# A change to a kernel

A Trainium2 kernel in raw Bass. Each change is traced through the code before it is run; then its result is given, and at the end why.

## The kernel

This version passes the check below. Parts that the changes do not touch are left out, as marked.

~~~python
import concourse.bass as bass
from concourse import mybir
from contextlib import ExitStack
def build(nc, B, T, HID, H, F, NE, TOPK,
          x, x_t, wq_t, wkv_t, wo_t, rope_cos, rope_sin, gate_w, expert_bias, w_all,
          c_expert, c_token, c_tile, c_tri, out):
    f32, f32r, bf16, i32 = mybir.dt.float32, mybir.dt.float32r, mybir.dt.bfloat16, mybir.dt.int32
    ALU, ACT, AX = mybir.AluOpType, mybir.ActivationFunctionType, mybir.AxisListType
    ds = bass.ds
    P, PLOG = 128, 7
    N = B * T
    D = HID // H
    KC = HID // P
    HG = P // D
    NG = H // HG
    CH = 512
    NCH = N // CH
    QT = T // P
# ... lines 19 to 21 left out
    FP = F // KC
    W3, W2, WW = KC * F, 2 * KC * F, 2 * KC * F + KC * HID
    SCALE = float(D) ** -0.5
# ... lines 25 to 28 left out
    VW = 2 * D + 1
    SR = 3 * D
    assert NSPLIT * SPLIT == (NE + 1) * WW
    def dram(name, shape, dt):
        return nc.dram_tensor(name, shape, dt).ap()
    q_dram = dram("q_dram", (2, NG, HG, D, N), f32)
    k_dram = dram("k_dram", (SR + 1, N), f32)
    v_dram = dram("v_dram", (P, NT, VW), f32)
# ... lines 37 to 43 left out
    def sem(stack, name):
        return stack.enter_context(nc.semaphore(name))
    def sb(stack, name, shape, dt=f32):
        return stack.enter_context(nc.sbuf_tensor(name, shape, dt))
    def wait_alone(eng, s, value):
        eng.wait_ge(s, value)
        eng.sem_inc(s_passed, 1)
    s_passed = sem(top, "s_passed")
    psum = top.enter_context(nc.psum_tensor("psum", [P, 8, 512], f32))
    ident = sb(top, "ident", [P, P])
    identb = sb(top, "identb", [P, P], bf16)
    mask_q = sb(top, "mask_q", [P, P], bf16)
    mask_k = sb(top, "mask_k", [P, HG, P], bf16)
    logits = sb(top, "logits", [P, NT, NE])
    pos = sb(top, "pos", [P, TOPK, NT], i32)
    def projections():
        with ExitStack() as st:
            xt = sb(st, "xt", [P, 2, KC, CH])
            xh = sb(st, "xh", [P, 2, KC, CH], f32r)
            xl = sb(st, "xl", [P, 2, KC, CH], f32r)
# ... lines 64 to 66 left out
            wq = sb(st, "wq", [P, KC, H, 2, D // 2])
            cos = sb(st, "cos", [P, H, D // 2])
            sin = sb(st, "sin", [P, H, D // 2])
            t1 = sb(st, "t1", [P, 2, H, D // 2])
            kst = sb(st, "kst", [SR + 1, 2, CH], f32r)
            vt = sb(st, "vt", [P, CH])
            vst = sb(st, "vst", [P, 2, CH // P, VW], f32r)
            qhi = sb(st, "qhi", [P, 2, CH], f32r)
            qlo = sb(st, "qlo", [P, 2, CH], f32r)
# ... lines 76 to 88 left out
            def _(sp):
# ... lines 90 to 94 left out
                for r in range(2):
                    sp.sem_inc(s_kv[r], 32)
                    sp.sem_inc(s_q[r], 32)
                with sp.Fori(0, NCH // 2) as i:
                    for r in range(2):
                        c = 2 * i + r
                        for g in range(NG):
                            sp.wait_ge(s_ev, UN * c + UN + 2 + g)
                            for part, src in ((0, qhi), (1, qlo)):
                                dst = q_dram[part, g].rearrange("j d n -> (j d) n")
                                sp.dma_start(dst[:, ds(c * CH, CH)], src[:, g % 2, :].bitcast(f32)
                                             ).then_inc(s_q[g % 2], 16)
                        sp.wait_ge(s_ev, UN * c + UN + UN)
                        sp.dma_start(k_dram[:, ds(c * CH, CH)], kst[:, r, :].bitcast(f32)).then_inc(s_kv[r], 16)
                        sp.dma_start(v_dram[:, ds(c * (CH // P), CH // P), :],
# ... lines 110 to 114 left out
            def _(pool):
                x_cols = x_t.rearrange("(c p) n -> p c n", p=P)
                def load(c, r):
                    wait_alone(pool, s_xl, c + 1)
                    pool.dma_start(xt[:, r, :, :], x_cols[:, :, ds(c * CH, CH)]).then_inc(s_x[r], 16)
                load(0, 0)
                load(1, 1)
                pool.memset(ident[:, :], 0.0).then_inc(s_init, 1)
                pool.memset(mask_q[:, :], 0.0).then_inc(s_init, 1)
# ... lines 124 to 126 left out
                pool.affine_select(out=ident[:, :], in_=ident[:, :], compare_op=ALU.not_equal, fill=1.0,
                                   base=0, pattern=[[-1, P]], channel_multiplier=1).then_inc(s_init, 1)
                pool.affine_select(out=mask_q[:, :], in_=mask_q[:, :], compare_op=ALU.is_ge, fill=MASKED,
                                   base=0, pattern=[[-1, P]], channel_multiplier=1).then_inc(s_init, 1)
                pool.affine_select(out=mask_k[:, :, :], in_=mask_k[:, :, :], compare_op=ALU.is_ge, fill=MASKED,
                                   base=0, pattern=[[0, HG], [1, P]], channel_multiplier=-1).then_inc(s_init, 1)
                pool.wait_ge(s_init, 7)
                pool.tensor_copy(identb[:, :], ident[:, :]).then_inc(s_init, 1)
# ... lines 135 to 140 left out
            def _(pe):
                pe.wait_ge(s_rot, 1)
                pe.wait_ge(s_init, 8)
                with pe.Fori(0, NCH // 2) as i:
                    for r in range(2):
                        c = 2 * i + r
                        pe.wait_ge(s_xl, c + 3)
                        for n in range(1 + NG):
                            pe.wait_ge(s_ev, UN * c + n + 1)
                            for k in range(KC):
                                for m, (a, b) in enumerate(((wh, xh), (wl, xh), (wh, xl))):
                                    mm = nc.tensor.matmul(psum[:, n, :], a[:, k, n * P:(n + 1) * P], b[:, r, k, :],
                                                          start=(k == 0 and m == 0), stop=(k == KC - 1 and m == 2))
                            mm.then_inc(s_mm, 1)
                        wait_alone(pe, s_vt, c + 1)
                        wait_alone(pe, s_ev, UN * c + UN)
                        for j in range(CH // P):
                            mm = nc.tensor.transpose(psum[:, NG + 1, j * D:(j + 1) * D],
                                                     vt[SR:P, j * P:(j + 1) * P], ident[SR:P, SR:P])
                        mm.then_inc(s_mm, 1)
# ... lines 161 to 167 left out
            def _(dve):
                dve.sem_inc(s_ev, UN)
                dve.sem_inc(s_xl, 2)
                dve.wait_ge(s_w, 48)
                turned = w[:, :, P:].rearrange("p c (h e d) -> p c h e d", e=2, d=D // 2)
                for k in range(KC):
                    a, b = wq[:, k, :, 0, :], wq[:, k, :, 1, :]
                    for half, (first, second, op) in enumerate(((cos, sin, ALU.subtract), (sin, cos, ALU.add))):
                        n = 2 * k + half
                        if n >= 1:
                            dve.wait_ge(s_step, 3 * n)
                        nc.vector.tensor_tensor(t1[:, 0], a, first[:, :, :], ALU.mult).then_inc(s_step, 1)
                        nc.vector.tensor_tensor(t1[:, 1], b, second[:, :, :], ALU.mult).then_inc(s_step, 1)
                        dve.wait_ge(s_step, 3 * n + 2)
                        nc.vector.tensor_tensor(turned[:, k, :, half, :], t1[:, 0], t1[:, 1], op).then_inc(s_step, 1)
# ... lines 183 to 188 left out
                nc.vector.memset(kst[SR:SR + 1, :, :].bitcast(f32), 1.0).then_inc(s_k, 1)
                nc.vector.memset(vst[:, :, :, D:D + 1].bitcast(f32), 1.0).then_inc(s_k, 1)
# ... lines 191 to 195 left out
                def chunk(c, i, r, prepare):
                    dve.wait_ge(s_kv[r], 32 * i + 32)
                    dve.wait_ge(s_mm, UN * c + MM0 + 1)
                    nc.vector.tensor_copy(kst[0:SR, r, :], psum[0:SR, 0, :]).then_inc(s_k, 1)
                    nc.vector.tensor_copy(vt[SR:P, :], psum[SR:P, 0, :]).then_inc(s_vt, 1)
                    dve.wait_ge(s_k, c + 3)
                    nc.vector.tensor_tensor(kst[2 * D:SR, r, :], psum[2 * D:SR, 0, :],
                                            kst[2 * D:SR, r, :].bitcast(f32), ALU.subtract).then_inc(s_ev, 1)
# ... lines 204 to 210 left out
                    v_turned = psum[:, NG + 1, 0:CH // P * D].rearrange("p (j d) -> p j d", d=D)
                    nc.vector.tensor_copy(vst[:, r, :, 0:D], v_turned).then_inc(s_vh, 1)
                    dve.wait_ge(s_vh, c + 1)
                    nc.vector.tensor_tensor(vst[:, r, :, D + 1:VW], v_turned, vst[:, r, :, 0:D].bitcast(f32),
# ... lines 215 to 218 left out
            def _(act):
# ... lines 220 to 230 left out
                act.sem_inc(s_mm, MM0)
                round_x(0, 0, 0)
                chunks(act, chunk)
    def attention():
        NQ = 2 * QT
        steps = [(Q, s, 2 * s, min(2, Q % QT + 1 - 2 * s)) for Q in range(NQ) for s in range((Q % QT + 2) // 2)]
        NS = len(steps)
        LAG = 3
# ... lines 239 to 256 stand in the diff
            for n, (Qn, _, _, nj) in enumerate(steps):
                side, shifts = [("shift", Q) for Q in shifts], []
                work, time = work + fixed[n], time + nj
                while todo and (first[todo[0][0]] - 3 <= n or n == NS - 2 or
                                (work < rate * time and todo[0][0] <= Qn + LOOK)):
                    Q, e = todo.pop(0)
                    side.append(e)
# ... lines 264 to 279 stand in the diff
        CUTS = 4
        with ExitStack() as st:
            qs = [sb(st, f"qs{r}", [SR + 1, HG, T], f32r) for r in range(2)]
            ks = [sb(st, f"ks{r}", [SR + 1, T], f32r) for r in range(2)]
            vs = [sb(st, f"vs{r}", [P, QT, VW], f32r) for r in range(2)]
            probs = sb(st, "probs", [P, 3, 2, HG * P])
            phi = sb(st, "phi", [P, RING, 2, HG * P], f32r)
            plo = sb(st, "plo", [P, RING, 2, HG * P], f32r)
            o_t = sb(st, "o_t", [VW, 2, HG * P])
            attn = [sb(st, f"attn{r}", [P, QT, HG, D]) for r in range(2)]
            mparts = sb(st, "mparts", [P, MR, HG, T // CH])
            mfull = sb(st, "mfull", [P, MR, HG])
            mrow = sb(st, "mrow", [HG, MR, P], f32r)
            raw = sb(st, "raw", [P, SPLIT])
            whi = sb(st, "whi", [P, SPLIT], f32r)
            wlo = sb(st, "wlo", [P, SPLIT], f32r)
            rden = sb(st, "rden", [P, 2, HG, 1])
            olo = sb(st, "olo", [P, 2, HG, D])
            osum = sb(st, "osum", [P, 2, HG, D])
            s_ld = [sem(st, f"s2_ld{r}") for r in range(2)]
# ... lines 300 to 306 stand in the diff
            score_bank = lambda n: 2 + 2 * (n % 2)
            out_bank = lambda Q: 6 + Q % 2
# ... lines 309 to 314 stand in the diff
                eng.wait_ge(s, (i + (1 if n >= 0 else 0)) * len(mine) + mine.index(m) + 1)
            @block.sync
            def _(sp):
                attn_rows = attn_dram.rearrange("(t p) n -> p t n", p=P)
                def load(i, r):
                    b, g = i // (NG // 2), 2 * (i % (NG // 2)) + r
                    sp.dma_start(ks[r][:, :].bitcast(f32), k_dram[:, ds(b * T, T)]).then_inc(s_ld[r], 16)
                    for row, part in ((0, 0), (D, 1), (2 * D, 0)):
                        src = q_dram[part].rearrange("g j d n -> d g j n")[:, ds(g, 1), :, ds(b * T, T)]
# ... lines 324 to 332 stand in the diff
                    r, q = tile_of(Q)
                    sp.wait_ge(s_read, number(i, more, ("shift", Q)) + 3)
                    sp.wait_ge(s_row, 16 * ((0 if i is None else i * NQ) + Q) + 16)
                    sp.dma_start(qs[r][SR:SR + 1, :, q * P:(q + 1) * P].bitcast(f32),
                                 mrow[:, Q % MR, :].bitcast(f32)).then_inc(s_row, 16)
                def round_(i, more):
                    for kind, Q, *_ in orders[more]:
# ... lines 340 to 346 stand in the diff
                sp.sem_inc(s_at[1], 16)
                sp.sem_inc(s_row, 16)
                load(0, 0)
                load(0, 1)
                for Q in range(TA):
                    shift_row(None, True, Q)
                with sp.Fori(0, ROUNDS - 1) as i:
                    round_(i, True)
                round_(ROUNDS - 1, False)
                for r in range(2):
                    sp.wait_ge(s_at[r], 16 + 16 * ROUNDS)
# ... lines 358 to 388 stand in the diff
                    r, q = tile_of(Q)
                    if s == 0:
                        pe.wait_ge(s_row, 16 * NQ * i + 16 * Q + 32)
                    pe.wait_ge(s_ex, i * NS + n + 1)
                    for jj in range(nj):
                        j = j0 + jj
                        o = psum[:, score_bank(n) + jj, :]
                        mm = nc.tensor.matmul(o, ks[r][:, j * P:(j + 1) * P], qs[r][:, :, q * P:(q + 1) * P],
                                              start=True, stop=(j != q))
                        if j == q:
                            mm = nc.tensor.matmul(o, identb[:, :], mask_k[:, :, :], start=False, stop=True)
                    mm.then_inc(s_sc, 1)
                def values(i, n):
                    Q, s, j0, nj = steps[n]
# ... lines 403 to 409 stand in the diff
                            mm = nc.tensor.matmul(psum[0:VW, out_bank(Q), :], vs[r][:, j, :], part[:, n % RING, jj, :],
                                                  start=(j == 0 and part is phi), stop=(j == q and part is plo))
                    mm.then_inc(s_pv, 1)
                def round_(i, more):
# ... lines 414 to 425 stand in the diff
                    for e in tail:
                        side(i, more, e)
                for e in prologue:
                    side(None, True, e)
                with pe.Fori(0, ROUNDS - 1) as i:
                    round_(i, True)
                round_(ROUNDS - 1, False)
            @block.scalar
# ... lines 434 to 440 stand in the diff
                    act.wait_ge(s_sc, i * NS + n + 1)
                    wait_lo(act, i, n - 3)
                    nc.scalar.activation(probs[:, n % 3, 0:nj, :], psum[:, score_bank(n):score_bank(n) + nj, :],
                                         ACT.Exp, scale=SCALE).then_inc(s_ex, 1)
                def round_probs(i, n):
                    nj = steps[n][3]
                    act.wait_ge(s_ex, i * NS + n + 3)
                    act.wait_ge(s_pv, i * NS + n + 1)
                    nc.scalar.activation(phi[:, n % RING, 0:nj, :], probs[:, n % 3, 0:nj, :], ACT.Copy
                                         ).then_inc(s_hi, 1)
# ... lines 451 to 457 stand in the diff
                        round_probs(i, n)
                        for Q in range(NQ):
                            if last_step[Q] + LAG + 1 == n:
                                copy_out(i, Q)
                    for Q in range(NQ):
# ... lines 463 to 469 left out
            def _(pool):
                pool.sem_inc(s_lop, len(by_pool))
                pool.sem_inc(s_ws, 2 * CUTS)
# ... lines 473 to 494 left out
                assert PIECES * len(stages) <= len(by_pool)
                gap = len(by_pool) // (PIECES * len(stages))
                with pool.Fori(0, ROUNDS) as i:
                    for m, n in enumerate(by_pool):
                        wait_alone(pool, s_hi, i * NS + n + 1)
                        rest_of_probs(nc.gpsimd, i, n, s_lop)
                        if m % gap == 0 and m // gap < PIECES * len(stages):
                            stages[m // gap % len(stages)](i * PIECES + m // gap // len(stages))
# ... lines 503 to 539 stand in the diff
                        rest_of_probs(nc.vector, i, n, s_lod)
                dve.sem_inc(s_read, 2)
                dve.sem_inc(s_lod, len(by_dve))
# ... lines 543 to 554 stand in the diff
                        side(i, more, e)
                for e in prologue:
                    side(None, True, e)
                with dve.Fori(0, ROUNDS - 1) as i:
                    round_(i, True)
                round_(ROUNDS - 1, False)
    def post_attention():
        with ExitStack() as st:
# ... lines 563 to 575 left out
            s_ld = [sem(st, f"s3_ld{r}") for r in range(2)]
# ... lines 577 to 583 left out
            def _(sp):
                sp.dma_start(wo[:, :, :], wo_t.rearrange("(c p) n -> p c n", p=P)).then_inc(s_w, 16)
                sp.dma_start(gw[:, :, :], gate_w.rearrange("(c p) n -> p c n", p=P)).then_inc(s_w, 16)
                def load(t, r):
                    sp.wait_ge(s_y, t + 1)
                    sp.dma_start(at[:, r, :], attn_dram[ds(t * P, P), :]).then_inc(s_ld[r], 16)
                    sp.dma_start(xs[:, r, :], x[ds(t * P, P), :]).then_inc(s_ld[r], 16)
                def store(t, r):
                    sp.wait_ge(s_x1, t + 1)
                    sp.dma_start(x1_dram[ds(t * P, P), :], x1[:, r, :]).then_inc(s_st[r], 16)
                sp.sem_inc(s_st[0], 16)
                sp.sem_inc(s_st[1], 16)
                load(0, 0)
                load(1, 1)
                with sp.Fori(0, NT // 2 - 1) as i:
                    for r in range(2):
                        load(2 * i + 2 + r, r)
                        store(2 * i + r, r)
                store(NT - 2, 0)
                store(NT - 1, 1)
# ... lines 604 to 606 left out
            def _(pe):
                def project(t, i, r):
                    pe.wait_ge(s_ld[r], 32 * i + 32)
                    pe.wait_ge(s_ac, t + 1)
                    for k in range(KC):
                        mm = nc.tensor.transpose(psum[:, 0, k * P:(k + 1) * P], at[:, r, k * P:(k + 1) * P], ident[:, :])
                    mm.then_inc(s_ta, 1)
                    pe.wait_ge(s_ac, t + 2)
                    pe.wait_ge(s_y, t + 2)
                    for k in range(KC):
                        mm = nc.tensor.matmul(psum[:, 1, :], att[:, r, k, :], wo[:, k, :],
                                              start=(k == 0), stop=(k == KC - 1))
                    mm.then_inc(s_pr, 1)
                def gate(t, i, r):
                    pe.wait_ge(s_x1, t + 1)
                    pe.wait_ge(s_xc, t + 1)
                    for k in range(KC):
                        mm = nc.tensor.transpose(psum[:, 2, k * P:(k + 1) * P], x1[:, r, k * P:(k + 1) * P], ident[:, :])
                    mm.then_inc(s_tx, 1)
                    pe.wait_ge(s_xc, t + 2)
                    pe.wait_ge(s_gc, t + 1)
                    for k in range(KC):
                        mm = nc.tensor.matmul(psum[:, 3, 0:NE], xt[:, r, k, :], gw[:, k, :],
                                              start=(k == 0), stop=(k == KC - 1))
                    mm.then_inc(s_g, 1)
# ... lines 632 to 642 left out
            def _(act):
# ... lines 644 to 654 left out
                act.sem_inc(s_ac, 1)
                act.sem_inc(s_xc, 1)
# ... lines 657 to 669 left out
            def _(dve):
                def norm(t, i, r):
                    dve.wait_ge(s_pr, t + 1)
                    nc.vector.tensor_tensor(y[:, r, :], psum[:, 1, :], xs[:, r, :], ALU.add).then_inc(s_y, 1)
# ... lines 674 to 678 left out
                    nc.vector.tensor_scalar(mv[:, r, 1:2], mv[:, r, 1:2], EPS, None, ALU.add).then_inc(s_var, 1)
                    dve.wait_ge(s_std, t + 1)
                    nc.vector.reciprocal(rstd[:, r:r + 1], std[:, r:r + 1]).then_inc(s_ln, 1)
                    dve.wait_ge(s_ln, 3 * t + 3)
                    dve.wait_ge(s_st[r], 16 * i + 16)
                    nc.vector.tensor_scalar(x1[:, r, :], y[:, r, :], mv[:, r, 0:1], rstd[:, r:r + 1],
                                            ALU.subtract, ALU.mult).then_inc(s_x1, 1)
# ... lines 686 to 689 left out
                dve.sem_inc(s_y, 2)
                dve.sem_inc(s_gc, 1)
# ... lines 692 to 700 left out
    def expert_tiles(st, name, n_tiles, shared, block, xin, ybuf, score_of, weights_of, s_ld, s_used, s_y, s_st,
# ... lines 702 to 709 left out
        s = {n: sem(st, f"{name}_{n}") for n in names}
        XB, UB, GB, HB, YB = 0, 1, 2, 3, 4
        out_done = s["dn"]
        @block.tensor
        def _(pe):
            def turn_x(t, i, r):
                pe.wait_ge(s_ld[r], 16 * i + 16)
                for k in range(KC):
                    mm = nc.tensor.transpose(psum[:, XB, k * P:(k + 1) * P], xin[:, r, k * P:(k + 1) * P], ident[:, :])
                mm.then_inc(s_used, 1)
            def up(t):
                w = weights_of(pe, t, True)
                pe.wait_ge(s["xlo"], t + 1)
                for bank, col in ((UB, 0), (GB, W3)):
                    for k in range(KC):
                        for n, (a, part) in enumerate(((xh, 0), (xh, 1), (xl, 0))):
                            mm = nc.tensor.matmul(psum[:, bank, 0:F], a[:, k, :], w(P, part, col + k * F, F),
                                                  start=(k == 0 and n == 0), stop=(k == KC - 1 and n == 2))
                mm.then_inc(s["up"], 1)
            def turn_h(t):
                pe.wait_ge(s["h"], t + 1)
                for k in range(KC):
                    mm = nc.tensor.transpose(psum[0:FP, HB, k * P:(k + 1) * P], h[:, k * FP:(k + 1) * FP], ident[:, :])
                mm.then_inc(s["th"], 1)
            def down(t, w):
                pe.wait_ge(s["hlo"], t + 1)
                pe.wait_ge(s_y, t + 1)
                for k in range(KC):
                    for n, (a, part) in enumerate(((hh, 0), (hh, 1), (hl, 0))):
                        mm = nc.tensor.matmul(psum[:, YB, :], a[:, k, :], w(FP, part, W2 + k * HID, HID),
                                              start=(k == 0 and n == 0), stop=(k == KC - 1 and n == 2))
                mm.then_inc(s["dn"], 1)
            pe.sem_inc(s["dn"], 1)
# ... lines 743 to 759 left out
        def _(act):
# ... lines 761 to 794 left out
        def _(dve):
            def gated(t):
                dve.wait_ge(s["silu"], t + 1)
                nc.vector.scalar_tensor_tensor(out=h[:, :], in0=psum[:, GB, 0:F], scalar=score_of(t), in1=gact[:, :],
                                               op0=ALU.mult, op1=ALU.mult).then_inc(s["h"], 1)
# ... lines 800 to 809 left out
            def add_residual(t, i, r):
# ... lines 811 to 814 left out
                nc.vector.tensor_tensor(ybuf[:, r, :], psum[:, YB, :], ybuf[:, r, :], ALU.add).then_inc(s_y, 1)
# ... lines 816 to 832 left out
    def experts():
        NK = NT * TOPK
        with ExitStack() as outer:
# ... lines 836 to 841 left out
            def routing():
                with ExitStack() as st:
# ... lines 844 to 863 left out
                    def _(sp):
# ... lines 865 to 870 left out
                    def _(act):
# ... lines 872 to 874 left out
                    def _(pe):
# ... lines 876 to 881 left out
                    def _(dve):
# ... lines 883 to 891 left out
                        then(v.reduce_max(row["mx"][:, :, 0], logits[:, :, :], axis=AX.X))
                        then(v.tensor_tensor(a["shifted"][:, :, :], logits[:, :, :],
                                             row["mx"][:, :, :].to_broadcast(TE), ALU.subtract))
                        dve.sem_inc(s_exp, 1)
                        dve.wait_ge(s_exp, 2)
                        then(v.reduce_sum(row["sum"][:, :, 0], a["expd"][:, :, :], axis=AX.X))
                        then(v.reciprocal(row["inv"][:, :, :], row["sum"][:, :, :]))
                        then(v.tensor_tensor(a["score"][:, :, :], a["expd"][:, :, :],
                                             row["inv"][:, :, :].to_broadcast(TE), ALU.mult))
                        dve.wait_ge(s_in, 80)
                        then(v.tensor_tensor(a["biased"][:, :, :], a["score"][:, :, :],
                                             ex["bias"][:, :, :].to_broadcast(TE), ALU.add))
                        entries = entry[:, :, :].rearrange("p (t k) e -> p t k e", k=TOPK)
                        for k, oh in enumerate(("oh0", "oh1")):
                            then(v.reduce_max(row["best"][:, :, 0], a["biased"][:, :, :], axis=AX.X))
                            then(v.tensor_tensor(a["eq"][:, :, :], a["biased"][:, :, :],
                                                 row["best"][:, :, :].to_broadcast(TE), ALU.is_equal))
                            then(v.scalar_tensor_tensor(out=a["cand"][:, :, :], in0=a["eq"][:, :, :],
                                                        scalar=-float(NE), in1=ex["iota"][:, :, :].to_broadcast(TE),
# ... lines 911 to 920 left out
                        dve.sem_inc(s_m, 1)
# ... lines 922 to 967 left out
            def shared_expert():
                with ExitStack() as st:
# ... lines 970 to 973 left out
                    s_ld = [sem(st, f"s5_ld{r}") for r in range(2)]
# ... lines 975 to 982 left out
                    def _(sp):
# ... lines 984 to 989 left out
                        def load(t, r):
                            sp.wait_ge(s_used, t + 1)
                            sp.dma_start(xin[:, r, :], x1_dram[ds(t * P, P), :]).then_inc(s_ld[r], 16)
# ... lines 993 to 995 left out
                        def store(t, r):
                            sp.wait_ge(s_y, t + 2)
                            sp.dma_start(y_dram[ds(t * P, P), :], ybuf[:, r, :]).then_inc(s_st[r], 16)
                        sp.sem_inc(s_st[0], 16)
                        sp.sem_inc(s_st[1], 16)
# ... lines 1001 to 1015 left out
                    def _(pool):
# ... lines 1017 to 1029 left out
                    def _(act):
                        act.sem_inc(s_used, 2)
                        act.sem_inc(s_y, 1)
                    @block.tensor
                    def _(pe):
                        pe.wait_ge(s_wl, 32)
                    expert_tiles(st, "e5", NT, True, block, xin, ybuf, lambda t: 1.0, weights_of,
                                 s_ld, s_used, s_y, s_st, residual=s_fill)
            def routed_experts():
                with ExitStack() as st:
# ... lines 1040 to 1042 left out
                    s_ld = [sem(st, f"s6_ld{r}") for r in range(2)]
# ... lines 1044 to 1053 left out
                    def _(act):
                        act.sem_inc(s_used, 2)
                        act.sem_inc(s_y, 1)
# ... lines 1057 to 1060 left out
                    def _(pool):
                        with pool.Fori(0, RT // 2) as i:
                            for r in range(2):
# ... lines 1064 to 1067 left out
                                pool.indirect_dma_start(xin[:, r, :], None, x1_dram,
                                                        bass.IndirectOffsetOnAxis(ap=idx[:, r:r + 1], axis=0)
                                                        ).then_inc(s_ld[r], 16)
                    @block.sync
                    def _(sp):
                        sp.sem_inc(s_st[0], 16)
                        sp.sem_inc(s_st[1], 16)
# ... lines 1075 to 1085 left out
                        def store(t, r):
                            sp.wait_ge(s_y, t + 2)
                            sp.dma_start(r_dram[ds(t * P, P), :], ybuf[:, r, :]).then_inc(s_st[r], 16)
# ... lines 1089 to 1102 left out
    def combine():
        with ExitStack() as st:
# ... lines 1105 to 1113 left out
            s_ld = [sem(st, f"s7_ld{r}") for r in range(2)]
# ... lines 1115 to 1120 left out
            def _(sp):
                with sp.Fori(0, NT // 2) as i:
                    for r in range(2):
                        t = 2 * i + r
                        sp.wait_ge(s_o, t + 1)
                        sp.dma_start(ys[:, r, :], y_dram[ds(t * P, P), :]).then_inc(s_ld[r], 16)
            @block.scalar
            def _(act):
                act.sem_inc(s_st[0], 16)
                act.sem_inc(s_st[1], 16)
                act.sem_inc(s_o, 2)
# ... lines 1132 to 1141 left out
            def _(pool):
# ... lines 1143 to 1154 left out
            def _(dve):
                v = nc.vector
                LN = 5
                with dve.Fori(0, NT // 2) as i:
                    for r in range(2):
                        t = 2 * i + r
                        dve.wait_ge(s_ld[r], 16 * i + 16)
                        dve.wait_ge(s_gt[r], 32 * i + 32)
                        v.tensor_tensor(g0[:, r, :], g0[:, r, :], g1[:, r, :], ALU.add).then_inc(s_ln, 1)
                        dve.wait_ge(s_ln, LN * t + 1)
                        v.tensor_tensor(ys[:, r, :], ys[:, r, :], g0[:, r, :], ALU.add).then_inc(s_ln, 1)
# ... lines 1166 to 1170 left out
                        v.tensor_scalar(mv[:, 1:2], mv[:, 1:2], EPS, None, ALU.add).then_inc(s_var, 1)
                        dve.wait_ge(s_std, t + 1)
                        v.reciprocal(rstd[:, :], std[:, :]).then_inc(s_ln, 1)
                        dve.wait_ge(s_ln, LN * t + 5)
                        dve.wait_ge(s_st[r], 16 * i + 16)
                        v.tensor_scalar(o[:, r, :], ys[:, r, :], mv[:, 0:1], rstd[:, :],
                                        ALU.subtract, ALU.mult).then_inc(s_o, 1)
# ... lines 1178 to 1183 left out
def kernel(**inputs):
# ... lines 1185 to 1190 left out
    B, T, HID = x.shape
    D = a["attn_Wk"].shape[0]
    H = HID // D
    NE, _, F = a["ffn_w1"].shape
    TOPK, P = 2, 128
# ... lines 1196 to 1198 left out
    FP = F // KC
    order = np.concatenate([np.arange(0, D, 2), np.arange(1, D, 2)])
    heads = (np.arange(H)[:, None] * D + order[None, :]).reshape(-1)
    half = D // 2
# ... lines 1203 to 1238 left out
~~~

## The check

Each version is built for the chip and then run in the instruction-level simulator with its race detector on. The run must end, and the outputs must be finite and agree with the reference within bounds. A version can fail by a data race, a semaphore race, a deadlock, NaN or inf, wrong values, a read of memory that it has not written, or a refusal by the build. The simulator fills memory that was never written with NaN and refuses most reads of bytes that still belong to an earlier tile.

## Change 1, to the kernel above

~~~diff
--- before.py
+++ after.py
@@ -239,18 +239,23 @@
         RING = 4
         last_step = {t[0]: n for n, t in enumerate(steps)}
         MR = 8
-        TA = 4
+        TA = 3
         LOOK = min(MR - 2, QT // 2)
         by_pool = [n for n in range(NS) if n % 3 == 2]
         by_dve = [n for n in range(NS) if n % 3 != 2]
+        chunk_width = lambda Q, c: min(CH, Q % QT * P + P - c * CH)
         turn_step = {Q: n + LAG + 2 for Q, n in last_step.items()}
         def max_events(Q):
-            return [("max", Q, h, c) for h in range(HG) for c in range((Q % QT * P + P + CH - 1) // CH)]
+            events = []
+            for c in range((Q % QT * P + P + CH - 1) // CH):
+                heads = min(HG, CH // chunk_width(Q, c))
+                events += [("max", Q, h, c, heads) for h in range(0, HG, heads)]
+            return events
         def plan(more):
             todo = [(Q, e) for Q in range(TA, NQ + (TA if more else 0)) for e in max_events(Q)]
             fixed = [(nj * CH if n in by_dve else 0) + 600 * (n in turn_step.values())
                      for n, (_, _, _, nj) in enumerate(steps)]
-            columns = lambda e: 60 + min(CH, e[1] % QT * P + P - e[3] * CH)
+            columns = lambda e: 60 + e[4] * chunk_width(e[1], e[3])
             rate = (sum(fixed) + sum(columns(e) for _, e in todo)) / sum(t[3] for t in steps)
             first = [n for n, t in enumerate(steps) if t[1] == 0] + [NS + n for n, t in enumerate(steps) if t[1] == 0]
             after, work, time, shifts = [], 0, 0, []
@@ -264,16 +269,20 @@
                     work += columns(e)
                     if not todo or todo[0][0] != Q:
                         shifts.append(Q)
-                side += [("turn", Q) for Q in range(NQ) if turn_step[Q] == n]
+                side = [("turn", Q) for Q in range(NQ) if turn_step[Q] == n] + side
                 after.append(side)
             return after, [("turn", Q) for Q in range(NQ) if turn_step[Q] >= NS]
+        def parts_of(events):
+            banked = [e for e in events if e[0] != "turn"]
+            return [e for e in events if e[0] == "turn"], banked[:len(banked) // 2], banked[len(banked) // 2:]
         prologue = [e for Q in range(TA) for e in max_events(Q) + [("shift", Q)]]
         plans = {more: plan(more) for more in (True, False)}
         orders = {more: [e for side in after for e in side] + tail for more, (after, tail) in plans.items()}
-        A0, NA = len(prologue), len(orders[True])
-        index = {more: {e: n for n, e in enumerate(order)} for more, order in orders.items()}
+        index = {more: {e: n for n, e in enumerate(e for e in order if e[0] != "turn")}
+                 for more, order in orders.items()}
+        A0, NA = len(prologue), len(index[True])
         assert A0 % 2 == 0 and NA % 2 == 0 and NS % 3 == 0 and NS % RING == 0 and NQ % MR == 0
-        assert index[True]["turn", QT - 1] < index[True]["max", NQ, 0, 0]
+        assert orders[True].index(("turn", QT - 1)) < orders[True].index(max_events(NQ)[0])
         ROUNDS = NU // 2
         PIECES = NSPLIT // ROUNDS
         assert NSPLIT % ROUNDS == 0
@@ -300,7 +309,7 @@
             s_side, s_read = sem(st, "s2_side"), sem(st, "s2_read")
             s_sc, s_ex, s_hi = sem(st, "s2_sc"), sem(st, "s2_ex"), sem(st, "s2_hi")
             s_lod, s_lop, s_pv, s_oc = sem(st, "s2_lod"), sem(st, "s2_lop"), sem(st, "s2_pv"), sem(st, "s2_oc")
-            s_mf, s_row, s_turn = sem(st, "s2_mf"), sem(st, "s2_row"), sem(st, "s2_turn")
+            s_mf, s_row, s_trn, s_turn = sem(st, "s2_mf"), sem(st, "s2_row"), sem(st, "s2_trn"), sem(st, "s2_turn")
             s_at = [sem(st, f"s2_at{r}") for r in range(2)]
             s_wl, s_ws, s_wst = sem(st, "s2_wl"), sem(st, "s2_ws"), sem(st, "s2_wst")
             block = st.enter_context(nc.Block())
@@ -309,6 +318,8 @@
             tile_of = lambda Q: (Q % NQ // QT, Q % QT)
             def number(i, more, e):
                 return prologue.index(e) if i is None else A0 + i * NA + index[more][e]
+            def side_bank(i, more, e):
+                return (prologue.index(e) if i is None else index[more][e]) % 2
             def wait_lo(eng, i, n):
                 m = n % NS
                 mine, s = (by_dve, s_lod) if m in by_dve else (by_pool, s_lop)
@@ -324,9 +335,9 @@
                         sp.dma_start(qs[r][row:row + D, :, :].bitcast(f32), src.rearrange("d g j n -> d (g j) n")
                                      ).then_inc(s_ld[r], 16)
                     sp.dma_start(vs[r][:, :, :].bitcast(f32), v_dram[:, ds(b * QT, QT), :]).then_inc(s_ld[r], 16)
-                def store(i, more, r):
+                def store(i, r):
                     b, g = i // (NG // 2), 2 * (i % (NG // 2)) + r
-                    sp.wait_ge(s_read, number(i, more, ("turn", r * QT + QT - 1)) + 3)
+                    sp.wait_ge(s_turn, 4 * NQ * i + 4 * (r * QT + QT) + 8)
                     sp.dma_start(attn_rows[:, ds(b * QT, QT), ds(g * P, P)],
                                  attn[r][:, :, :, :].rearrange("p t j d -> p t (j d)")).then_inc(s_at[r], 16)
                 def shift_row(i, more, Q):
@@ -340,7 +351,7 @@
                         if kind == "shift":
                             shift_row(i, more, Q)
                         elif kind == "turn" and Q % QT == QT - 1:
-                            store(i, more, Q // QT)
+                            store(i, Q // QT)
                             if more:
                                 load(i + 1, Q // QT)
                 sp.sem_inc(s_at[0], 16)
@@ -358,31 +369,34 @@
             @block.tensor
             def _(pe):
                 def side(i, more, e):
-                    n = number(i, more, e)
-                    bank = (prologue.index(e) if i is None else index[more][e]) % 2
-                    Q = e[1]
+                    kind, Q = e[:2]
                     r, q = tile_of(Q)
-                    unit_round = 0 if i is None else i + Q // NQ
-                    pe.wait_ge(s_read, n + 1)
-                    if e[0] == "max":
-                        _, _, h, c = e
-                        if q == 0 and h == 0 and c == 0:
-                            pe.wait_ge(s_ld[r], 80 * unit_round + 80)
-                        w = min(CH, q * P + P - c * CH)
+                    if kind == "turn":
+                        pe.wait_ge(s_oc, i * NQ + Q + 3)
+                        for h in range(HG):
+                            mm = nc.tensor.transpose(psum[:, out_bank(Q), h * VW:(h + 1) * VW],
+                                                     o_t[:, Q % 2, h * P:(h + 1) * P], ident[0:VW, 0:VW])
+                        mm.then_inc(s_trn, 1)
+                        return
+                    bank = side_bank(i, more, e)
+                    if kind == "max":
+                        _, _, h0, c, heads = e
+                        if h0 == 0 and q == 0:
+                            pe.wait_ge(s_ld[r], 80 * (0 if i is None else i + Q // NQ) + 80)
+                        pe.wait_ge(s_read, number(i, more, e) + 1)
+                        w = chunk_width(Q, c)
                         diag = c * CH + w == q * P + P
-                        mm = nc.tensor.matmul(psum[:, bank, 0:w], qs[r][0:SR, h, q * P:(q + 1) * P],
-                                              ks[r][0:SR, c * CH:c * CH + w], start=True, stop=not diag)
-                        if diag:
-                            mm = nc.tensor.matmul(psum[:, bank, w - P:w], identb[:, :], mask_q[:, :],
-                                                  start=False, stop=True)
-                    elif e[0] == "shift":
+                        for m in range(heads):
+                            mm = nc.tensor.matmul(psum[:, bank, m * w:(m + 1) * w],
+                                                  qs[r][0:SR, h0 + m, q * P:(q + 1) * P],
+                                                  ks[r][0:SR, c * CH:c * CH + w], start=True, stop=not diag)
+                            if diag:
+                                mm = nc.tensor.matmul(psum[:, bank, (m + 1) * w - P:(m + 1) * w], identb[:, :],
+                                                      mask_q[:, :], start=False, stop=True)
+                    else:
+                        pe.wait_ge(s_read, number(i, more, e) + 1)
                         pe.wait_ge(s_mf, (0 if i is None else i * NQ) + Q + 1)
                         mm = nc.tensor.transpose(psum[0:HG, bank, 0:P], mfull[:, Q % MR, :], ident[:, :])
-                    else:
-                        pe.wait_ge(s_oc, i * NQ + Q + 3)
-                        for h in range(HG):
-                            mm = nc.tensor.transpose(psum[:, bank, h * VW:(h + 1) * VW],
-                                                     o_t[:, Q % 2, h * P:(h + 1) * P], ident[0:VW, 0:VW])
                     mm.then_inc(s_side, 1)
                 def scores(i, n):
                     Q, s, j0, nj = steps[n]
@@ -403,7 +417,7 @@
                     r, q = tile_of(Q)
                     wait_lo(pe, i, n)
                     if s == 0:
-                        pe.wait_ge(s_oc, i * NQ + Q + 1)
+                        pe.wait_ge(s_turn, 4 * NQ * i + 4 * Q + 3)
                     for jj in range(nj):
                         j = j0 + jj
                         for part in (phi, plo):
@@ -414,12 +428,12 @@
                     after, tail = plans[more]
                     for n in range(NS):
                         scores(i, n)
-                        half = len(after[n]) // 2
-                        for e in after[n][:half]:
+                        turns, some, others = parts_of(after[n])
+                        for e in turns + some:
                             side(i, more, e)
                         if n >= LAG:
                             values(i, n - LAG)
-                        for e in after[n][half:]:
+                        for e in others:
                             side(i, more, e)
                     for n in range(NS - LAG, NS):
                         values(i, n)
@@ -434,7 +448,7 @@
             def _(act):
                 def copy_out(i, Q):
                     act.wait_ge(s_pv, i * NS + last_step[Q] + RING + 1)
-                    act.wait_ge(s_turn, 3 * NQ * i + 3 * Q + 1)
+                    act.wait_ge(s_turn, 4 * NQ * i + 4 * Q + 1)
                     nc.scalar.activation(o_t[:, Q % 2, :], psum[0:VW, out_bank(Q), :], ACT.Copy).then_inc(s_oc, 1)
                 def exps(i, n):
                     nj = steps[n][3]
@@ -451,7 +465,7 @@
                 act.sem_inc(s_ex, 2)
                 act.sem_inc(s_pv, RING)
                 act.sem_inc(s_oc, 2)
-                act.sem_inc(s_turn, 6)
+                act.sem_inc(s_turn, 8)
                 with act.Fori(0, ROUNDS) as i:
                     for n in range(NS):
                         exps(i, n)
@@ -503,37 +517,38 @@
             @block.vector
             def _(dve):
                 def side(i, more, e):
-                    n = number(i, more, e)
-                    bank = (prologue.index(e) if i is None else index[more][e]) % 2
-                    Q = e[1]
+                    kind, Q = e[:2]
                     r, q = tile_of(Q)
+                    if kind == "turn":
+                        if q == 0:
+                            dve.wait_ge(s_at[r], 16 * i + 16)
+                        dve.wait_ge(s_trn, i * NQ + Q + 1)
+                        turned = psum[:, out_bank(Q), 0:HG * VW].rearrange("p (h v) -> p h v", v=VW)
+                        nc.vector.reciprocal(rden[:, Q % 2, :, :], turned[:, :, D:D + 1]).then_inc(s_turn, 1)
+                        nc.vector.tensor_copy(olo[:, Q % 2, :, :], turned[:, :, D + 1:VW]).then_inc(s_turn, 1)
+                        dve.wait_ge(s_turn, 4 * NQ * i + 4 * Q + 10)
+                        nc.vector.tensor_tensor(osum[:, Q % 2, :, :], turned[:, :, 0:D], olo[:, Q % 2, :, :], ALU.add
+                                                ).then_inc(s_turn, 1)
+                        dve.wait_ge(s_turn, 4 * NQ * i + 4 * Q + 11)
+                        nc.vector.tensor_tensor(attn[r][:, q, :, :], osum[:, Q % 2, :, :],
+                                                rden[:, Q % 2, :, :].to_broadcast([P, HG, D]),
+                                                ALU.mult).then_inc(s_turn, 1)
+                        return
+                    n, bank = number(i, more, e), side_bank(i, more, e)
                     dve.wait_ge(s_side, n + 1)
-                    if e[0] == "max":
-                        _, _, h, c = e
-                        w = min(CH, q * P + P - c * CH)
-                        nc.vector.reduce_max(mparts[:, Q % MR, h, c:c + 1], psum[:, bank, 0:w], axis=AX.X
+                    if kind == "max":
+                        _, _, h0, c, heads = e
+                        w = chunk_width(Q, c)
+                        nc.vector.reduce_max(mparts[:, Q % MR, h0:h0 + heads, c],
+                                             psum[:, bank, 0:heads * w].rearrange("p (h w) -> p h w", w=w), axis=AX.X
                                              ).then_inc(s_read, 1)
-                        nchunk = (q * P + P + CH - 1) // CH
-                        if h == HG - 1 and c == nchunk - 1:
+                        if e == max_events(Q)[-1]:
                             dve.wait_ge(s_read, n + 3)
-                            nc.vector.reduce_max(mfull[:, Q % MR, :], mparts[:, Q % MR, :, 0:nchunk], axis=AX.X
+                            nc.vector.reduce_max(mfull[:, Q % MR, :], mparts[:, Q % MR, :, 0:c + 1], axis=AX.X
                                                  ).then_inc(s_mf, 1)
-                    elif e[0] == "shift":
+                    else:
                         nc.vector.tensor_scalar(mrow[:, Q % MR, :], psum[0:HG, bank, 0:P], -1.0, None, ALU.mult
                                                 ).then_inc(s_read, 1)
-                    else:
-                        if q == 0:
-                            dve.wait_ge(s_at[r], 16 * i + 16)
-                        turned = psum[:, bank, 0:HG * VW].rearrange("p (h v) -> p h v", v=VW)
-                        nc.vector.reciprocal(rden[:, Q % 2, :, :], turned[:, :, D:D + 1]).then_inc(s_turn, 1)
-                        nc.vector.tensor_copy(olo[:, Q % 2, :, :], turned[:, :, D + 1:VW]).then_inc(s_turn, 1)
-                        dve.wait_ge(s_turn, 3 * NQ * i + 3 * Q + 8)
-                        nc.vector.tensor_tensor(osum[:, Q % 2, :, :], turned[:, :, 0:D], olo[:, Q % 2, :, :], ALU.add
-                                                ).then_inc(s_turn, 1)
-                        dve.wait_ge(s_turn, 3 * NQ * i + 3 * Q + 9)
-                        nc.vector.tensor_tensor(attn[r][:, q, :, :], osum[:, Q % 2, :, :],
-                                                rden[:, Q % 2, :, :].to_broadcast([P, HG, D]),
-                                                ALU.mult).then_inc(s_read, 1)
                 def rest(i, n):
                     if n in by_dve:
                         dve.wait_ge(s_hi, i * NS + n + 1)
@@ -543,12 +558,12 @@
                 def round_(i, more):
                     after, tail = plans[more]
                     for n in range(NS):
-                        half = len(after[n]) // 2
-                        for e in after[n][:half]:
+                        turns, some, others = parts_of(after[n])
+                        for e in some:
                             side(i, more, e)
                         if n >= 1:
                             rest(i, n - 1)
-                        for e in after[n][half:]:
+                        for e in turns + others:
                             side(i, more, e)
                     rest(i, NS - 1)
                     for e in tail:
~~~

### Trace

1. The diff in order.
- Plan: `TA` 4 to 3; `chunk_width`; `max_events` packs several heads into one event with a fifth field; turns move to the front of `side`.
- `parts_of` splits turns from bank 0/1 events; `index`, `A0`, `NA` leave turns out.
- New semaphore `s_trn`; `side_bank`; `store` waits on `s_turn`.
- PE: the turn's transposes go to `out_bank(Q)`; the max event loops over heads; `values` waits on `s_turn`; issue order changes.
- ACT: `copy_out` and the `s_turn` preset (8) use 4 increments per turn.
- DVE: the turn reads `out_bank(Q)` behind `s_trn`; max reduces a 3-D view; turns run after `rest`.

2. Sizes. `vt[SR:P]` against `D` columns gives D=32, HG=4, SR=96, VW=65. NS%3, NS%4 and NQ%8 fit QT=16 (NS=144, NQ=32); T is not printed, so QT=16 serves for the hand run, with 4 and 12 checked for parity.

3. Do the parity asserts hold? Events per q: 1, 2, 4, 4, then 5, 6, 8, 8, with 4 more per further chunk. Prologue for TA=3: 1+2+4 plus 3 shifts = 10, even. One half holds 11+27+43+59=140; NA = 280+32 = 312, even. QT=4 gives 30, QT=12 gives 186. The banks therefore alternate correctly across rounds. Turn 15 sits at step 71+5=76, while max 32 cannot enter before Qn=26, so the order assert holds.

4. Does TA=3 make row 3 late? first[3]=4, so max 3 is forced by n=1, its shift by n=2, and `scores` needs it at n=4. SP's prologue loop uses the same TA. For the next round Q=32 to 34 are forced out by n=NS-2 and their shifts by NS-1. In time.

5. `s_read` accounting. Preset 2; each banked event adds one, and turns no longer do. PE event n waits n+1, meaning read n-2 finished, the prior user of that bank. The `mfull` wait of n+3 covers read n. `shift_row` waits `number+3`. PE and DVE both issue `some` before `others`, the order `index` uses. Counts agree.

6. Packed max. For q=1, w=256 and heads=2: head 0 writes columns 0:256, its mask 128:256, head 1 writes 256:512, its mask 384:512. The question is whether head 1's start=True destroys head 0. The Trainium skill's PSUM page says a first matmul clears bits over the bank and not data, so a finished group keeps its values; the mask of each head comes before the next start and adds onto columns whose bits its own matmul just set. Groups are sequential, never interleaved. q=0 fills 4×128=512 columns, exactly one bank; w=384 gives one head. The mask's stop covering only the last 128 columns of a wider group is also the earlier form; what is new is a start beside it, and for the values of head 0 the data rule covers that.

7. The reduction. Input `[P, heads, w]`, output `mparts[:, Q % MR, h0:h0+heads, c]` of `[P, heads]`: legal for VectorE from one PSUM input. At q=4, c=0 gives four events and c=1 (w=128) gives one with four heads; all `[h, c]` entries are written before `0:c+1` is read. Slot reuse at Q+8: LOOK is at most 6, so shift Q-8 has been read through `s_side` before max Q.

8. `s_turn` values. Preset 8, four per turn. In turn 0 of round 0: after reciprocal and copy 10, the wait is 10; after the add 11, the wait is 11; the product makes 12. The store for r=0 waits 4·16+8=72, which is 8+64, all sixteen turns. For the last turn of a round, 4·32+8=136 matches as well. Next round's turn 0 waits 128+10=138, again two above 136.

9. Can `values` overwrite `out_bank(Q)` while turn Q-2 reads it? The wait is 4Q+3 = 8+4(Q-2)+3: reciprocal, copy and add have completed, the only three PSUM readers. Q=0 of round 1 waits 131, the third increment of turn 30. Transposes into the same bank wait `s_oc` ≥ Q+3, preset 2 plus copies through Q, so ACT has left it. 4·65=260 columns fit one bank. Ordered on both sides.

10. `o_t[:, Q % 2]` reuse: `copy_out` waits 4Q+1, the reciprocal of turn Q-2, which waited `s_trn`, so the transposes of Q-2 finished. `rden` and `osum` reuse: the fourth instruction of turn Q-2 takes the count to 4Q+4, and turn Q-1 already waited 4Q+6 on DVE before turn Q. This replaces the ordering that the old `s_read` chain supplied.

11. Does the reordering deadlock? Tightest place: turn Q and the first `values` of Q+2 in one iteration, when Q+1 has one step. Q=15: turn at 76; first[17]=73, values(73) at iteration 76. PE issues turns and `some`, then waits in `values` for count 63. DVE takes `some` (already issued by PE), `rest(75)` if it owns it, then turn 15. `rest(75)` needs `round_probs(75)`, which needs values(71), issued at 74. ACT's copy 15 comes at iteration 75, needing values(71) and turn 13. No arrow returns to values(73). Q=0 is the same shape: turn at 5, values(2) at 5. Had DVE's turn stood behind `others`, PE would have been stuck; it stands before.

12. Tail: turn 31 (143+5=148) runs after values(143) on PE and after rest(143) on DVE. Its ACT copy falls in the partly left-out final loop, unchanged apart from the count 4Q+1, which turn 29 meets.

13. SP: turns now lead each side, so `store` and `load` may stand before a shift row. Nothing in turn 15 waits on that row, and `load` overwrites `ks`, `qs`, `vs` of slot 0 only after all its scores, values and turns. PE's `s_ld` wait is kept for q=0, whose only event has h0=0; thresholds stay 80 per load.

14. `s_trn`: only PE increments it, one per turn, and DVE waits i·NQ+Q+1. ACT's preset of `s_turn` precedes its first copy, hence every DVE increment and the turn waits that depend on it. No ambiguous wait appears.

15. Weighing: no step left a fault. The riskiest new access is the turn's use of `out_bank(Q)`, closed by `pe.wait_ge(s_turn, 4 * NQ * i + 4 * Q + 3)` together with the `s_oc` wait; next is several start flags in one bank, safe because each group finishes first. The forecast is a pass.

Verdict before the run: it passes the check (chance of passing: 86 in 100).

### Result

The version passed the check.

## Why change 1 passed

A near version deadlocked:

~~~text
DeadlockException: Deadlock detected!
simulate(): machine quiescent with 33 timeline(s) still parked — deadlock:
  core 0 I-11974: parked on SemWait { wait: SyncWait { sync_type: semaphore, id: 134, ant_name: Some("s2_trn"), wait_mode: sem_ge_imm, wait_value: Some(241), wait_reg: None }, receive_overhead_ns: 7 }
  core 0 I-1313: parked on SemWait { wait: SyncWait { sync_type: semaphore, id: 124, ant_name: Some("s2_read"), wait_mode: sem_ge_imm, wait_value: Some(2370), wait_reg: None }, receive_overhead_ns: 0 }
[cut]
~~~

From that version to this one:

~~~diff
--- before.py
+++ after.py
@@ -273,4 +273,7 @@
                 after.append(side)
             return after, [("turn", Q) for Q in range(NQ) if turn_step[Q] >= NS]
+        def parts_of(events):
+            banked = [e for e in events if e[0] != "turn"]
+            return [e for e in events if e[0] == "turn"], banked[:len(banked) // 2], banked[len(banked) // 2:]
         prologue = [e for Q in range(TA) for e in max_events(Q) + [("shift", Q)]]
         plans = {more: plan(more) for more in (True, False)}
@@ -426,10 +429,10 @@
                     for n in range(NS):
                         scores(i, n)
-                        half = len(after[n]) // 2
-                        for e in after[n][:half]:
+                        turns, some, others = parts_of(after[n])
+                        for e in turns + some:
                             side(i, more, e)
                         if n >= LAG:
                             values(i, n - LAG)
-                        for e in after[n][half:]:
+                        for e in others:
                             side(i, more, e)
                     for n in range(NS - LAG, NS):
@@ -556,10 +559,10 @@
                     after, tail = plans[more]
                     for n in range(NS):
-                        half = len(after[n]) // 2
-                        for e in after[n][:half]:
+                        turns, some, others = parts_of(after[n])
+                        for e in some:
                             side(i, more, e)
                         if n >= 1:
                             rest(i, n - 1)
-                        for e in after[n][half:]:
+                        for e in turns + others:
                             side(i, more, e)
                     rest(i, NS - 1)
~~~

The tightest place is a turn in the same step as `values` of tile Q+2. `values` waits `s_turn` for `4 * NQ * i + 4 * Q + 3`, the third increment of the turn two tiles back. PE must therefore issue that turn's transposes first. `for e in turns + some:` ahead of `values(i, n - LAG)` guarantees it.

The near version split the whole list with `half = len(after[n]) // 2`. A side holding one turn alone gives half 0, so the turn falls behind `values`, and PE waits for a turn whose transposes it has yet to issue.

With NQ = 32, 241 = 7·32 + 16 + 1: DVE is parked in turn 16 of round 7. That turn has step 72 + 5 = 77, where PE calls `values(74)`, tile 18's first, needing the third increment of turn 16. PE's own park is in the cut part, and the side's length of one is likely, not printed. The `s_read` wait of 2370 is likely `shift_row`, held up behind PE: number 2367 + 3.

Bank 0/1 events keep one order on both engines, and DVE runs `turns + others` after `rest`, so its turn does not stand behind events that PE issues after `values`. The deciding rule, that an engine stuck in a wait issues nothing later, rests on code and message.

On a chip. No chip run of this version is shown, and a pass in the simulator leaves that open.

The trace in hindsight. The forecast was right. Step 11 decided it: it paired the turn with `values` of Q+2 in one iteration and showed no arrow returning to `values`; step 9 gave the bank ordering. Step 11 is false in "waits in `values` for count 63": `values(73)` belongs to tile 17, so the count is 4·17 + 3 = 71, the third increment of turn 15 (8 + 60 + 3). The conclusion survives. The same step tested Q=15 and Q=0 and omitted Q=16, the equally tight case in which the near version stopped. QT=16, assumed in step 2, fits the message's 241. Step 12 rested partly on ACT's left-out final loop. The pass settles in the simulator the doubts about several starts in one bank and the parity of banks.

To carry over. When work in a per-step list becomes a prerequisite of an instruction placed at the list's midpoint, check lists of length one on each engine: halving by length can put the prerequisite behind its waiter.
